# Moving the key-part stores, the bias-part stores and the first head group's key-stack loads from the sync queue to the gpsimd queue

A Trainium2 kernel in raw Bass, reviewed for correctness before it was run.

## The reference

~~~python
import numpy as np
import jax
import jax.numpy as jnp
def _softmax(x, axis=-1):
    return jax.nn.softmax(x, axis=axis)
def _gelu(x):
    return jax.nn.gelu(x, approximate=True)
def _silu(x):
    return jax.nn.silu(x)
def _sigmoid(x):
    return jax.nn.sigmoid(x)
def _layernorm(x, axis=-1, eps=1e-05):
    m = jnp.mean(x, axis=axis, keepdims=True)
    v = jnp.var(x, axis=axis, keepdims=True)
    return (x - m) / jnp.sqrt(v + eps)
def _scatter_add(tgt, idx, src, axis=0):
    return tgt.at[idx].add(src)
def _segment_sum(src, seg, n):
    return jax.ops.segment_sum(src, seg, n)
kernel_name = 'mk_decoder_preln_d1_seqx_r4_97a4d4'
def setup_inputs(seed: int=0):
    np.random.seed(seed)
    _w = jnp.asarray
    def _rec_inputs():
        import jax
        import jax.numpy as jnp
        _rk = jax.random.key(seed)
        x = -0.0003929 + 0.9999 * jax.random.normal(jax.random.fold_in(_rk, 1), (1, 2048, 256), jnp.float32)
        _lenS = 2048 - jax.random.randint(jax.random.fold_in(_rk, 7), (1,), 0, max(1, 2048 // 4) + 1, jnp.int32)
        _lenS2 = 1601 - jax.random.randint(jax.random.fold_in(_rk, 8), (1,), 0, max(1, 1601 // 4) + 1, jnp.int32)
        _ctx_768P = jax.random.normal(jax.random.fold_in(_rk, 11), (1, 16, 192), jnp.float32)
        _ctx_768c = jax.random.dirichlet(jax.random.fold_in(_rk, 511), 0.3 * jnp.ones((16,), jnp.float32), (1, 1601))
        _ctx_768t = jnp.einsum('bsk,bkd->bsd', _ctx_768c, _ctx_768P)
        _ctx_768t = _ctx_768t * jax.lax.rsqrt(jnp.mean(jnp.square(_ctx_768t)) + 1e-12) * 0.953939
        ctx_768 = -0.00055796 + 0.999787 * (_ctx_768t + 0.3 * jax.random.normal(jax.random.fold_in(_rk, 611), (1, 1601, 192), jnp.float32))
        return (x, ctx_768)
    x, ctx_768 = _rec_inputs()
    def _L0_attn_setup():
        import jax, jax.numpy as jnp
        import numpy as np
        import math
        D_MODEL = 256
        HEAD_DIM = 128
        BATCH, SEQ = (4, 1024)
        key = jax.random.key(seed)
        ks = jax.random.split(key, 10)
        s_in = 1.0 / math.sqrt(D_MODEL)
        s_out = 1.0 / math.sqrt(HEAD_DIM)
        x = jax.random.normal(ks[0], (BATCH, SEQ, D_MODEL), dtype=jnp.float32)
        wavelengths = jnp.arange(1, HEAD_DIM + 1, dtype=jnp.float32) * 2.0 * math.pi / HEAD_DIM
        phase_bias = jnp.zeros((HEAD_DIM,), dtype=jnp.float32)
        Wq = jax.random.uniform(ks[1], (HEAD_DIM, D_MODEL), jnp.float32, -s_in, s_in)
        bq = jax.random.uniform(ks[2], (HEAD_DIM,), jnp.float32, -s_in, s_in)
        Wk = jax.random.uniform(ks[3], (HEAD_DIM, D_MODEL), jnp.float32, -s_in, s_in)
        bk = jax.random.uniform(ks[4], (HEAD_DIM,), jnp.float32, -s_in, s_in)
        Wv = jax.random.uniform(ks[5], (HEAD_DIM, D_MODEL), jnp.float32, -s_in, s_in)
        bv = jax.random.uniform(ks[6], (HEAD_DIM,), jnp.float32, -s_in, s_in)
        Wo = jax.random.uniform(ks[7], (D_MODEL, HEAD_DIM), jnp.float32, -s_out, s_out)
        bo = jax.random.uniform(ks[8], (D_MODEL,), jnp.float32, -s_out, s_out)
        return {'x': x, 'wavelengths': wavelengths, 'phase_bias': phase_bias, 'Wq': Wq, 'bq': bq, 'Wk': Wk, 'bk': bk, 'Wv': Wv, 'bv': bv, 'Wo': Wo, 'bo': bo}
    _L0_attn_all = _L0_attn_setup()
    _L0_attn_in = {k: v for k, v in _L0_attn_all.items() if k in ('wavelengths', 'phase_bias', 'Wq', 'bq', 'Wk', 'bk', 'Wv', 'bv', 'Wo', 'bo')}
    del _L0_attn_all
    def _L0_xattn_setup():
        import jax, jax.numpy as jnp
        import numpy as np
        IMAGE_DIM = 256
        TEXT_DIM = 192
        NUM_HEADS = 16
        HEAD_DIM = IMAGE_DIM // NUM_HEADS
        key = jax.random.key(seed)
        ks = jax.random.split(key, 14)
        B, N, M = (4, 1024, 128)
        s_img = 1.0 / np.sqrt(IMAGE_DIM)
        s_txt = 1.0 / np.sqrt(TEXT_DIM)
        s_ff = 1.0 / np.sqrt(2 * IMAGE_DIM)
        return {'x': jax.random.normal(ks[0], (B, N, IMAGE_DIM), jnp.float32), 'y': jax.random.normal(ks[1], (B, M, TEXT_DIM), jnp.float32), 'Wq': jax.random.normal(ks[2], (IMAGE_DIM, IMAGE_DIM), jnp.float32) * s_img, 'bq': jax.random.normal(ks[3], (IMAGE_DIM,), jnp.float32) * s_img, 'Wk': jax.random.normal(ks[4], (TEXT_DIM, IMAGE_DIM), jnp.float32) * s_txt, 'bk': jax.random.normal(ks[5], (IMAGE_DIM,), jnp.float32) * s_txt, 'Wv': jax.random.normal(ks[6], (TEXT_DIM, IMAGE_DIM), jnp.float32) * s_txt, 'bv': jax.random.normal(ks[7], (IMAGE_DIM,), jnp.float32) * s_txt, 'W1': jax.random.normal(ks[8], (IMAGE_DIM, 2 * IMAGE_DIM), jnp.float32) * s_img, 'b1': jax.random.normal(ks[9], (2 * IMAGE_DIM,), jnp.float32) * s_img, 'W2': jax.random.normal(ks[10], (2 * IMAGE_DIM, IMAGE_DIM), jnp.float32) * s_ff, 'b2': jax.random.normal(ks[11], (IMAGE_DIM,), jnp.float32) * s_ff}
    _L0_xattn_all = _L0_xattn_setup()
    _L0_xattn_in = {k: v for k, v in _L0_xattn_all.items() if k in ('Wq', 'bq', 'Wk', 'bk', 'Wv', 'bv', 'W1', 'b1', 'W2', 'b2')}
    del _L0_xattn_all
    def _L0_ffn_setup():
        import jax, jax.numpy as jnp
        import numpy as np
        B, S, D, F, E = (4, 512, 256, 1024, 8)
        key = jax.random.key(seed)
        ks = jax.random.split(key, 7)
        s1 = 1.0 / np.sqrt(D)
        s2 = 1.0 / np.sqrt(F)
        x = jax.random.normal(ks[0], (B, S, D), dtype=jnp.float32)
        W1 = jax.random.uniform(ks[1], (E, D, F), jnp.float32, -s1, s1)
        b1 = jax.random.uniform(ks[2], (E, F), jnp.float32, -s1, s1)
        W2 = jax.random.uniform(ks[3], (E, F, D), jnp.float32, -s2, s2)
        b2 = jax.random.uniform(ks[4], (E, D), jnp.float32, -s2, s2)
        Wr = jax.random.uniform(ks[5], (D, E), jnp.float32, -s1, s1)
        br = jax.random.uniform(ks[6], (E,), jnp.float32, -s1, s1)
        return {'x': x, 'W1': W1, 'b1': b1, 'W2': W2, 'b2': b2, 'Wr': Wr, 'br': br}
    _L0_ffn_all = _L0_ffn_setup()
    _L0_ffn_in = {k: v for k, v in _L0_ffn_all.items() if k in ('W1', 'b1', 'W2', 'b2', 'Wr', 'br')}
    del _L0_ffn_all
    return {'x': x, 'ctx_768': ctx_768, 'L0_attn_wavelengths': _L0_attn_in['wavelengths'], 'L0_attn_phase_bias': _L0_attn_in['phase_bias'], 'L0_attn_Wq': _L0_attn_in['Wq'], 'L0_attn_bq': _L0_attn_in['bq'], 'L0_attn_Wk': _L0_attn_in['Wk'], 'L0_attn_bk': _L0_attn_in['bk'], 'L0_attn_Wv': _L0_attn_in['Wv'], 'L0_attn_bv': _L0_attn_in['bv'], 'L0_attn_Wo': _L0_attn_in['Wo'], 'L0_attn_bo': _L0_attn_in['bo'], 'L0_xattn_Wq': _L0_xattn_in['Wq'], 'L0_xattn_bq': _L0_xattn_in['bq'], 'L0_xattn_Wk': _L0_xattn_in['Wk'], 'L0_xattn_bk': _L0_xattn_in['bk'], 'L0_xattn_Wv': _L0_xattn_in['Wv'], 'L0_xattn_bv': _L0_xattn_in['bv'], 'L0_xattn_W1': _L0_xattn_in['W1'], 'L0_xattn_b1': _L0_xattn_in['b1'], 'L0_xattn_W2': _L0_xattn_in['W2'], 'L0_xattn_b2': _L0_xattn_in['b2'], 'L0_ffn_W1': _L0_ffn_in['W1'], 'L0_ffn_b1': _L0_ffn_in['b1'], 'L0_ffn_W2': _L0_ffn_in['W2'], 'L0_ffn_b2': _L0_ffn_in['b2'], 'L0_ffn_Wr': _L0_ffn_in['Wr'], 'L0_ffn_br': _L0_ffn_in['br']}
def reference(x, ctx_768, L0_attn_wavelengths, L0_attn_phase_bias, L0_attn_Wq, L0_attn_bq, L0_attn_Wk, L0_attn_bk, L0_attn_Wv, L0_attn_bv, L0_attn_Wo, L0_attn_bo, L0_xattn_Wq, L0_xattn_bq, L0_xattn_Wk, L0_xattn_bk, L0_xattn_Wv, L0_xattn_bv, L0_xattn_W1, L0_xattn_b1, L0_xattn_W2, L0_xattn_b2, L0_ffn_W1, L0_ffn_b1, L0_ffn_W2, L0_ffn_b2, L0_ffn_Wr, L0_ffn_br):
    import jax
    import jax.numpy as jnp
    def _L0_attn_ref(x, wavelengths, phase_bias, Wq, bq, Wk, bk, Wv, bv, Wo, bo):
        import jax, jax.numpy as jnp
        import numpy as np
        import math
        D_MODEL = 256
        HEAD_DIM = 128
        BATCH, SEQ = (4, 1024)
        Q = jnp.einsum('bsd,hd->bsh', x, Wq) + bq
        K = jnp.einsum('bsd,hd->bsh', x, Wk) + bk
        V = jnp.einsum('bsd,hd->bsh', x, Wv) + bv
        inv_w = 1.0 / (wavelengths + 1e-08)
        theta_q = Q * inv_w + phase_bias
        theta_k = K * inv_w + phase_bias
        sim = jnp.einsum('bqh,bkh->bqk', jnp.cos(theta_q), jnp.cos(theta_k)) + jnp.einsum('bqh,bkh->bqk', jnp.sin(theta_q), jnp.sin(theta_k))
        weights = jax.nn.softmax(sim / math.sqrt(HEAD_DIM), axis=-1)
        out = jnp.einsum('bqk,bkh->bqh', weights, V)
        return jnp.einsum('bqh,dh->bqd', out, Wo) + bo
    def _L0_xattn_ref(x, y, Wq, bq, Wk, bk, Wv, bv, W1, b1, W2, b2):
        import jax, jax.numpy as jnp
        import numpy as np
        IMAGE_DIM = 256
        TEXT_DIM = 192
        NUM_HEADS = 16
        HEAD_DIM = IMAGE_DIM // NUM_HEADS
        B, N, _ = x.shape
        M = y.shape[1]
        q = (x @ Wq + bq).reshape(B, N, NUM_HEADS, HEAD_DIM)
        k = (y @ Wk + bk).reshape(B, M, NUM_HEADS, HEAD_DIM)
        v = (y @ Wv + bv).reshape(B, M, NUM_HEADS, HEAD_DIM)
        scale = 1.0 / np.sqrt(HEAD_DIM)
        scores = jnp.einsum('bnhd,bmhd->bhnm', q, k) * scale
        attn = jax.nn.softmax(scores, axis=-1)
        out = jnp.einsum('bhnm,bmhd->bnhd', attn, v).reshape(B, N, IMAGE_DIM)
        h = jax.nn.relu(out @ W1 + b1)
        return h @ W2 + b2
    def _L0_ffn_ref(x, W1, b1, W2, b2, Wr, br):
        import jax, jax.numpy as jnp
        import numpy as np
        B, S, D, F, E = (4, 512, 256, 1024, 8)
        b, s, d = x.shape
        e = Wr.shape[1]
        logits = x @ Wr + br
        idx = jnp.argmax(logits, axis=-1)
        probs = jax.nn.softmax(logits, axis=-1)
        gates = jnp.take_along_axis(probs, idx[..., None], axis=-1)[..., 0]
        xf = x.reshape(-1, d)
        idxf = idx.reshape(-1)
        gf = gates.reshape(-1)
        out = jnp.zeros_like(xf)
        for ei in range(e):
            h = jax.nn.gelu(xf @ W1[ei] + b1[ei], approximate=False)
            y = h @ W2[ei] + b2[ei]
            mask = (idxf == ei).astype(xf.dtype)
            out = out + y * (gf * mask)[:, None]
        return out.reshape(b, s, d)
    x = x + _L0_attn_ref(_layernorm(x, axis=-1), L0_attn_wavelengths, L0_attn_phase_bias, L0_attn_Wq, L0_attn_bq, L0_attn_Wk, L0_attn_bk, L0_attn_Wv, L0_attn_bv, L0_attn_Wo, L0_attn_bo)
    x = x + _L0_xattn_ref(_layernorm(x, axis=-1), ctx_768, L0_xattn_Wq, L0_xattn_bq, L0_xattn_Wk, L0_xattn_bk, L0_xattn_Wv, L0_xattn_bv, L0_xattn_W1, L0_xattn_b1, L0_xattn_W2, L0_xattn_b2)
    x = x + _L0_ffn_ref(_layernorm(x, axis=-1), L0_ffn_W1, L0_ffn_b1, L0_ffn_W2, L0_ffn_b2, L0_ffn_Wr, L0_ffn_br)
    return x
_drawn_inputs = setup_inputs
def setup_inputs(seed=0):
    import zlib
    import numpy as np
    out = dict(_drawn_inputs(seed))
    spreads = {'L0_attn_phase_bias': (0.0, 2.0)}
    factors = {'L0_attn_wavelengths': 8.0,
     'L0_attn_Wq': 8.0,
     'L0_attn_bq': 43.484,
     'L0_attn_Wk': 8.0,
     'L0_attn_bk': 64.0,
     'L0_attn_Wv': 6.613,
     'L0_attn_bv': 2.719,
     'L0_attn_Wo': 2.706,
     'L0_xattn_bq': 5.908,
     'L0_xattn_bk': 64.0,
     'L0_ffn_b1': 8.0,
     'L0_ffn_b2': 8.0,
     'L0_ffn_br': 4.907}
    for name, (base, spread) in spreads.items():
        noise = np.random.default_rng([zlib.crc32(name.encode()), seed]).standard_normal(out[name].shape)
        drawn = base * np.exp(spread * noise) if base else spread * noise
        out[name] = jnp.asarray(drawn.astype(out[name].dtype))
    for name, factor in factors.items():
        out[name] = (out[name] * factor).astype(out[name].dtype)
    return out
~~~

## The kernel before

This version passed the check below.

Parts that the change does not touch are left out, as marked.

~~~python
from contextlib import ExitStack
import math
import concourse.bass as bass
from concourse import mybir
F32 = mybir.dt.float32
BF16 = mybir.dt.bfloat16
F16 = mybir.dt.float16
I32 = mybir.dt.int32
U32 = mybir.dt.uint32
ALU = mybir.AluOpType
ACT = mybir.ActivationFunctionType
AX = mybir.AxisListType
ds = bass.ds
P = 128
T = 2048
D = 256
KD = D // P
NT = T // P
QC = 512
NQ = T // QC
TPC = QC // P
HD = 128
S_PAIRS = NT // 2
M = 1601
YD = 192
YC = YD // 2
NH = 16
DH = D // NH
G = 4
NG = NH // G
MT = -(-M // P)
MLAST = M - (MT - 1) * P
VW = DH + 1
F1 = 512
NF1 = F1 // P
E = 8
F = 1024
NF = F // P
NB = (T + E * (P - 1)) // P
KCH = [(0, 400), (400, 400), (800, 400), (1200, 401)]
PARTS_Q = [0, 0, 0, 1, 1, 2]
PARTS_K = [0, 1, 2, 0, 1, 0]
RS = 6 * DH
EPS = 1e-5
TWO_PI = 2.0 * math.pi
C1 = 6.28125
C2 = TWO_PI - C1
MAGIC = 1.5 * 2.0 ** 23
PI_IN = 3.14159250
TAIL_LINKS = 34
LEAST_RECIPROCAL = 1e-30
class Chain:
    def __init__(self, eng, sem):
        self.eng, self.sem, self.base, self.n = eng, sem, 0, 0
    def inc(self, ins):
        self.n += 1
        ins.then_inc(self.sem, 1)
    def wait(self):
        self.eng.wait_ge(self.sem, self.base + self.n)
    def link(self, ins):
        self.inc(ins)
# ... lines 62 to 69 left out
def layer(nc, a, out):
    ctx = ExitStack()
    with ctx:
        def sb(name, shape, dt=F32):
            return ctx.enter_context(nc.sbuf_tensor(name, shape, dt))
        def sem(name):
            return ctx.enter_context(nc.semaphore(name))
        k_parts = nc.dram_tensor("k_parts", [3, D, M], BF16, kind="Internal").ap()
        q_parts = nc.dram_tensor("q_parts", [3, D, T], BF16, kind="Internal").ap()
        b1_parts = nc.dram_tensor("b1_parts", [3, E * F], BF16, kind="Internal").ap()
        x_slots = nc.dram_tensor("x_slots", [NB * P, D], F32, kind="Internal").ap()
        y_slots = nc.dram_tensor("y_slots", [NB * P, D], F32, kind="Internal").ap()
# ... lines 82 to 91 left out
        rows = sb("rows", [P, 2 * D + E])
        b1f = sb("b1f", [P, E * F // P])
        b1s = sb("b1s", [P, 3, E * F // P], BF16)
        ones_b = sb("ones_b", [3, P], BF16)
        w1_x = sb("w1_x", [P, KD, F1])
        wr = sb("wr", [P, KD, E])
        inv_w = sb("inv_w", [P, 2])
        bqk = sb("bqk", [P, 2])
        half_pi = sb("half_pi", [P, 1])
        ksum = sb("ksum", [P, KD, 4])
        kneg = sb("kneg", [P, KD])
        stats = sb("stats", [P, TPC, 6])
        mv = sb("mv", [P, TPC, 2])
        rstd = sb("rstd", [P, TPC])
        nt1 = sb("nt1", [P, TPC])
        nv = sb("nv", [P, TPC])
        rden_x = sb("rden_x", [P, TPC, G])
        rmin = sb("rmin", [P, TPC, G])
        small = sb("small", [P, 2])
        again = sb("again", [P, 1], I32)
        yT = w1e[0:YC, 0:2 * M].rearrange("p (c m) -> p c m", c=2)
        wk_x = w1e[0:YC, 3328:3840].rearrange("p (c n) -> p c n", c=2)
        wv_x = w1e[0:YC, 3840:4352].rearrange("p (c n) -> p c n", c=2)
        wqkv = w1e[:, 4352:5120].rearrange("p (w c n) -> p w c n", w=3, c=KD)
        bo_b = w1e[:, 9984:10240]
        wq_x = w1e[:, 15360:15872].rearrange("p (c n) -> p c n", c=KD)
        wo_s = w1e[:, 15872:16128]
        k_bf = w1e[:, 5120:5120 + 4864].bitcast(BF16)[:, 0:3 * KD * M].rearrange("p (j c m) -> p j c m", j=3, c=KD)
        xo = duo[:, 0:4096].rearrange("p (t n) -> p t n", t=NT)
        kf = duo[:, 0:KD * M].rearrange("p (c m) -> p c m", c=KD)
        b1p = duo[0:3, 0:4096].bitcast(BF16)
        xT = [duo[:, 4096 + 1024 * b:5120 + 1024 * b].rearrange("p (k t) -> p k t", k=KD) for b in range(2)]
        sc_hi = [arena[:, 4096 * w:4096 * w + 2048].bitcast(F16).rearrange("p (c t) -> p c t", c=2) for w in range(2)]
        sc_lo = [arena[:, 4096 * w + 2048:4096 * w + 4096].bitcast(BF16).rearrange("p (c t) -> p c t", c=2) for w in range(2)]
        v_s = arena[:, 8192:10240].rearrange("p (t n) -> p t n", t=NT)
        aT = arena[:, 10240:10752]
        o_raw = arena[:, 10752:11264]
        th = arena[:, 11264:12288].rearrange("p (w n) -> p w n", w=2)
        tn = arena[:, 12288:13312].rearrange("p (w n) -> p w n", w=2)
        acc0 = w1e[:, 12420:13444]
        b1r = w1e[:, 13444:13444 + E * F // P]
        acc = arena[:, 11264:12288]
        acc1 = arena[:, 12288:12800]
        rden = arena[:, 12800:13312]
        turns = arena[:, 13312:13824]
        xn2 = arena[:, 13312:14336].rearrange("p (t n) -> p t n", t=TPC)
        qf = arena[:, 14336:15360].rearrange("p (c n) -> p c n", c=KD)
        zero = duo[:, 4096:4096 + D]
        w2_x = arena[:, 15360:16384].rearrange("p (f n) -> p f n", f=NF1)
        q_bf = w1e[:, 13824:13824 + 1536].bitcast(BF16).rearrange("p (j c n) -> p j c n", j=3, c=KD)
        def stack(base, width):
            return base[0:RS].bitcast(BF16).rearrange("p (h n) -> p h n", h=G)[:, :, 0:width]
        qst = [stack(w1e[:, 8324:12420], T), stack(arena[:, 4096:8192], T), stack(arena[:, 0:4096], T), stack(arena[:, 4096:8192], T)]
        kst = [stack(w1e[:, 5120:8322], M), stack(arena[:, 11396:14598], M), stack(arena[:, 8192:11394], M), stack(arena[:, 11396:14598], M)]
        gp = pbuf[:, :, :].rearrange("p a n -> p (a n)")[:, 0:M]
        gpT = pbuf[:, 2:4, :].rearrange("p a n -> p (a n)")[:, 0:MT * P].rearrange("p (t n) -> p t n", n=P)
        gq, gk = qst[2][:, 0, :], kst[2][:, 0, :]
        def p_slot(i):
            return pbuf[:, i % 4, :] if i < 2 * MT - 2 else duo[:, 4096 + 1024 * (i % 2):5120 + 1024 * (i % 2)]
        oT = arena[:, 14848:14848 + QC]
        w2e = arena[:, :].rearrange("p (e n) -> p e n", e=E)
        w1v = w1e[:, :].rearrange("p (k n) -> p k n", k=KD)
        xn1 = w1e[:, 5120:9216].rearrange("p (t n) -> p t n", n=D)
        xn = pbuf[:, :, :].rearrange("p a (t n) -> p (a t) n", n=D)
        hs = [pbuf[:, b, :] for b in range(2)]
        hT = [pbuf[:, 2 + b, :].rearrange("p (f n) -> p f n", f=NF) for b in range(2)]
        vx = vbuf[:, 0:MT * NH * VW].rearrange("p (t n) -> p t n", t=MT)
        h_x = vbuf[:, 0:NF1 * QC].rearrange("p (f n) -> p f n", f=NF1)
        xn3T = vbuf[:, 2048:3072].rearrange("p (k n) -> p k n", k=KD)
        b2e = vbuf[:, 0:2048]
        xg = [vbuf[:, 2048 + 256 * b:2304 + 256 * b] for b in range(2)]
        xgT = [vbuf[:, 2560 + 256 * b:2816 + 256 * b].rearrange("p (k n) -> p k n", k=KD) for b in range(2)]
        ys = [vbuf[:, 3072 + 256 * b:3328 + 256 * b] for b in range(2)]
        lg, l2, rank, tot, oneh, *incl = [vbuf[:, P * i:P * i + P].rearrange("p (t e) -> p t e", e=E) for i in range(7)]
        VB = MT * NH * VW
        revi = sb("revi", [P, E])
        lmax = sb("lmax", [P, NT])
        gate = sb("gate", [P, NT])
        top = sb("top", [P, NT])
        nb = sb("nb", [P, E])
        cum = [sb(f"cum{i}", [P, E]) for i in range(2)]
        slot_f = sb("slot_f", [P, NT])
        slot = sb("slot", [P, NT], U32)
        bl_i, bl_f = (vbuf[:, VB + 24 * i:VB + 24 * i + 24] for i in range(2))
        bl_c = vbuf[:, 1024:1024 + 24 * E].rearrange("p (b e) -> p b e", e=E)
        bl_e = sb("bl_e", [P, 24], I32)
        yt = xn
        psum = ctx.enter_context(nc.psum_tensor("psum", [P, 8, 512], F32))
        ld_y = sem("ld_y"); ld_small = sem("ld_small"); ld_x = [sem(f"ld_x{q}") for q in range(NQ)]
        ld_ws = sem("ld_ws"); ld_wqkv = sem("ld_wqkv"); ld_w1e = sem("ld_w1e"); ld_w2e = sem("ld_w2e"); ld_b1e = sem("ld_b1e"); ld_b2e = sem("ld_b2e")
        consts = sem("consts"); zero_ok = sem("zero_ok"); zeroed = sem("zeroed")
        dve_own = sem("dve_own"); pool_own = sem("pool_own"); act_own = sem("act_own")
        k_proj = sem("k_proj"); k_evac = sem("k_evac"); k_split = sem("k_split"); k_stored = sem("k_stored")
        v_proj = sem("v_proj"); v_evac = sem("v_evac"); o_clear = sem("o_clear")
        col_ok = sem("col_ok"); xn_ok = sem("xn_ok"); xn_T = sem("xn_T"); xT_ok = sem("xT_ok")
        qkv_mm = sem("qkv_mm"); th_ok = sem("th_ok"); lo_ok = sem("lo_ok"); abs_ok = sem("abs_ok"); v_ok = sem("v_ok"); ones_ok = sem("ones_ok"); ang_ok = sem("ang_ok"); sc_ok = sem("sc_ok")
        bo_added = sem("bo_added")
        s_mm = sem("s_mm"); s_exp = sem("s_exp"); s_pv = sem("s_pv"); s_acc = sem("s_acc"); o_evac = sem("o_evac")
        acc_ok = sem("acc_ok"); den_mm = sem("den_mm"); aT_ok = sem("aT_ok"); wo_mm = sem("wo_mm"); res_ok = sem("res_ok")
        xn2_ok = sem("xn2_ok"); xn2_T = sem("xn2_T"); x2T_ok = sem("x2T_ok"); q_mm = sem("q_mm"); q_ok = sem("q_ok")
        q_split = sem("q_split"); q_stored = sem("q_stored")
        st_k0 = sem("st_k0"); st_q0 = sem("st_q0"); st_ld = [sem(f"st_ld{g}") for g in range(NG)]
        c_mm = sem("c_mm"); c_exp = sem("c_exp"); c_pv = sem("c_pv"); c_evac = sem("c_evac"); c_tr = sem("c_tr"); c_xo = sem("c_xo")
        bad_ok = sem("bad_ok"); bad_mm = sem("bad_mm"); flag_ok = sem("flag_ok")
        m_ld = sem("m_ld"); m_mm = sem("m_mm"); m_max = sem("m_max"); m_exp = sem("m_exp"); m_tr = sem("m_tr")
        m_pT = sem("m_pT"); m_pv = sem("m_pv"); m_out = sem("m_out"); m_red = sem("m_red")
        b2_added = sem("b2_added"); b1_stored = sem("b1_stored")
        f_tr = sem("f_tr"); f_xT = sem("f_xT"); f_h = sem("f_h"); f_relu = sem("f_relu"); f_y = sem("f_y"); f_res = sem("f_res")
        xn3_ok = sem("xn3_ok"); r_tr = sem("r_tr"); r_xT = sem("r_xT"); r_lg = sem("r_lg")
        r_sub = sem("r_sub"); r_exp = sem("r_exp"); r_one = sem("r_one"); r_rank = sem("r_rank"); r_slot = sem("r_slot"); r_blk = sem("r_blk")
        dispatched = sem("dispatched")
        g_ld = [sem(f"g_ld{b}") for b in range(2)]; g_tr = sem("g_tr"); g_xT = sem("g_xT"); g_h = sem("g_h")
        g_act = sem("g_act"); g_ht = sem("g_ht"); g_hTa = sem("g_hTa"); g_hTd = sem("g_hTd"); g_y = sem("g_y"); g_ys = sem("g_ys")
        g_st = [sem(f"g_st{b}") for b in range(2)]
        y_in = [sem(f"y_in{t}") for t in range(NT)]; o_ok = sem("o_ok"); o_st = sem("o_st")
        block = ctx.enter_context(nc.Block())
        BQ, PH, WL, BV = 0, 1, 2, 4
        BK = 3
        XBQ, XBK, XB1 = 5, 7, 9
        b2_b, bv_b, br_b = rows[:, 0:D], rows[:, D:2 * D], rows[:, 2 * D:]
        @block.sync
        def _(sp):
            xv = a["x"].rearrange("b (t p) n -> p (b t) n", p=P)
            for q in range(NQ):
                sp.dma_start(res[:, q * TPC:(q + 1) * TPC, :], xv[:, q * TPC:(q + 1) * TPC, :]).then_inc(ld_x[q], 16)
                if q == 0:
                    sp.dma_start(wqkv, a["wqkv"].rearrange("w (c p) n -> p w c n", c=KD)).then_inc(ld_wqkv, 16)
            sp.wait_ge(zero_ok, 1)
            for b in range(NB):
                sp.dma_start(x_slots[b * P:b * P + P, :], zero).then_inc(zeroed, 16)
            def q_stack(g, r, c0, cn, signal):
                sp.dma_start(qst[g][r * DH:(r + 1) * DH, :, c0:c0 + cn],
                             q_parts[PARTS_Q[r], g * G * DH:(g + 1) * G * DH, c0:c0 + cn].rearrange("(h d) t -> d h t", d=DH)
                             ).then_inc(signal, 16)
            def k_stack(g, r, signal):
                sp.dma_start(kst[g][r * DH:(r + 1) * DH, :, :],
                             k_parts[PARTS_K[r], g * G * DH:(g + 1) * G * DH, :].rearrange("(h d) m -> d h m", d=DH)
                             ).then_inc(signal, 16)
            sp.wait_ge(k_split, 1)
            for j in range(3):
                sp.dma_start(k_parts[j].rearrange("(c p) m -> p c m", c=KD), k_bf[:, j]).then_inc(k_stored, 16)
            for j in range(3):
                sp.dma_start(b1_parts[j].rearrange("(p n) -> p n", p=P), b1s[:, j]).then_inc(b1_stored, 16)
            sp.wait_ge(k_stored, 48)
            for r in range(6):
                k_stack(0, r, st_k0)
            for u in range(NQ):
                sp.wait_ge(q_split, u + 1)
                for j in range(3):
                    sp.dma_start(q_parts[j, :, u * QC:u * QC + QC].rearrange("(c p) t -> p c t", c=KD),
                                 q_bf[:, j]).then_inc(q_stored, 16)
                sp.wait_ge(q_stored, 48 * (u + 1))
                if u:
                    sp.wait_ge(st_q0, 96 * u)
                for r in range(6):
                    q_stack(0, r, u * QC, QC, st_q0)
            for g in range(1, NG):
                if g == 1:
                    sp.wait_ge(q_mm, 2 * NQ)
                    sp.wait_ge(q_split, NQ)
                if g == 3:
                    sp.wait_ge(c_mm, 2 * MT * NQ * 2)
                for r in range(6):
                    k_stack(g, r, st_ld[g])
                    q_stack(g, r, 0, T, st_ld[g])
                if g == 2:
                    sp.wait_ge(c_mm, 2 * MT * NQ)
                    sp.wait_ge(v_proj, MT)
                    for k in range(KD):
                        sp.dma_start(w1v[:, k, :].rearrange("p (e f) -> p e f", e=E),
                                     a["w1"][:, k * P:k * P + P, :].rearrange("e p f -> p e f")).then_inc(ld_w1e, 16)
            sp.wait_ge(flag_ok, 1)
            with sp.If(sp.value_load(again[0:1, 0:1], min_val=0, max_val=P) > 0):
                with sp.Fori(0, NH) as h:
                    sp.wait_ge(m_out, NT * h + 1)
                    for r in range(6):
                        sp.dma_start(gk[r * DH:(r + 1) * DH, :], k_parts[PARTS_K[r], ds(h * DH, DH), :]).then_inc(m_ld, 16)
                        sp.dma_start(gq[r * DH:(r + 1) * DH, :], q_parts[PARTS_Q[r], ds(h * DH, DH), :]).then_inc(m_ld, 16)
                sp.wait_ge(m_pv, NT * NH)
            sp.wait_ge(c_mm, 2 * MT * NQ * NG)
            sp.wait_ge(c_tr, NQ * NG)
            for e in range(E):
                if e == E - 1:
                    sp.wait_ge(f_tr, KD * NQ)
                    sp.wait_ge(b1_stored, 48)
                    sp.dma_start(b1p, b1_parts).then_inc(ld_b1e, 16)
                    sp.wait_ge(f_y, NQ)
                sp.dma_start(w2e[:, e, :].rearrange("p (f n) -> p f n", f=NF),
                             a["w2"][e].rearrange("(f p) n -> p f n", f=NF)).then_inc(ld_w2e, 16)
            sp.wait_ge(r_blk, 1)
            sp.dma_start(b2e, a["b2"].partition_broadcast(P)).then_inc(ld_b2e, 16)
            sp.wait_ge(dispatched, 16 * NT)
            sp.wait_ge(r_lg, NT)
            def load(b, j):
                sp.dma_start(xg[j], x_slots[ds(b * P, P), :]).then_inc(g_ld[j], 16)
            def store(b, j):
                sp.wait_ge(g_ys, b + 1)
                sp.dma_start(y_slots[ds(b * P, P), :], ys[j]).then_inc(g_st[j], 16)
            load(0, 0)
            load(1, 1)
            with sp.Fori(0, (NB - 3) // 2) as i:
                for j in range(2):
                    b = 2 * i + j
                    sp.wait_ge(g_tr, b + 1)
                    load(b + 2, j)
                    store(b, j)
            sp.wait_ge(g_tr, NB - 2)
            load(NB - 1, 0)
            for b in range(NB - 3, NB):
                store(b, b % 2)
            for t in range(NT):
                sp.wait_ge(o_ok, t + 1)
                sp.dma_start(out.rearrange("b (t p) n -> p (b t) n", p=P)[:, t, :], res[:, t, :]).then_inc(o_st, 16)
            sp.wait_ge(o_st, 16 * NT)
        @block.gpsimd
        def _(pool):
            ch = Chain(pool, pool_own)
            pool.memset(zero, 0.0).then_inc(zero_ok, 1)
            pool.memset(half_pi[:, :], math.pi / 2).then_inc(consts, 1)
            pool.memset(ones[:, :], 1.0).then_inc(consts, 1)
            pool.memset(ones_b[:, :], 1.0).then_inc(consts, 1)
            ch.inc(pool.memset(ident[:, :], 0.0))
            ch.inc(pool.memset(tri[:, :], 1.0))
            ch.wait()
            pool.affine_select(out=ident[:, :], in_=ident[:, :], compare_op=ALU.not_equal, fill=1.0, base=0,
                               pattern=[[-1, P]], channel_multiplier=1).then_inc(consts, 1)
            pool.affine_select(out=tri[:, :], in_=tri[:, :], compare_op=ALU.is_gt, fill=0.0, base=0,
                               pattern=[[1, P]], channel_multiplier=-1).then_inc(consts, 1)
            pool.iota(revi[:, :], [[-1, E]], base=E, channel_multiplier=0,
                      allow_small_or_imprecise_dtypes=True).then_inc(consts, 1)
            pool.iota(bl_i[:, :], [[1, 24]], base=0, channel_multiplier=0,
                      allow_small_or_imprecise_dtypes=True).then_inc(consts, 1)
            def low_parts(q):
                for w in range(2):
                    for c, src in ((1, th), (0, tn)):
                        pool.wait_ge(sc_ok, 4 * q + 2 * w + 2 - c)
                        pool.tensor_tensor(sc_lo[w][:, c, q * QC:q * QC + QC], src[:, w], sc_hi[w][:, c, q * QC:q * QC + QC],
                                           ALU.subtract).then_inc(lo_ok, 1)
            def add_bo(q):
                pool.wait_ge(xn_ok, q + 1)
                r = res[:, q * TPC:(q + 1) * TPC, :]
                pool.tensor_tensor(r, r, bo_b.unsqueeze(1).to_broadcast([P, TPC, D]), ALU.add).then_inc(bo_added, 1)
            pool.wait_ge(ld_small, 64)
            for q in range(NQ):
                low_parts(q)
            for q in range(NQ):
                add_bo(q)
            pool.wait_ge(k_evac, 2 * len(KCH))
            ch.link(pool.tensor_tensor(ksum[:, :, 0:2], ksum[:, :, 0:2], ksum[:, :, 2:4], ALU.add))
            ch.link(pool.tensor_tensor(ksum[:, :, 0:1], ksum[:, :, 0:1], ksum[:, :, 1:2], ALU.add))
            ch.link(pool.tensor_scalar(kneg[:, :], ksum[:, :, 0], -1.0 / M, None, ALU.mult))
            for c in range(KD):
                ch.inc(pool.tensor_scalar(kf[:, c], kf[:, c], kneg[:, c:c + 1], None, ALU.add))
            ch.wait()
            pool.wait_ge(xn_T, 2 * NQ)
            ch.link(pool.tensor_copy(k_bf[:, 0], kf[:, :, :]))
            ch.link(pool.tensor_tensor(kf, kf, k_bf[:, 0], ALU.subtract))
            ch.link(pool.tensor_copy(k_bf[:, 1], kf))
            ch.link(pool.tensor_tensor(kf, kf, k_bf[:, 1], ALU.subtract))
            ch.inc(pool.tensor_copy(k_bf[:, 2], kf))
            ch.link(pool.tensor_copy(b1s[:, 0], b1f[:, :]))
            ch.link(pool.tensor_tensor(b1r[:, :], b1f[:, :], b1s[:, 0], ALU.subtract))
            ch.link(pool.tensor_copy(b1s[:, 1], b1r[:, :]))
            ch.link(pool.tensor_tensor(b1r[:, :], b1r[:, :], b1s[:, 1], ALU.subtract))
            pool.tensor_copy(b1s[:, 2], b1r[:, :]).then_inc(k_split, 1)
            pool.wait_ge(xn2_ok, NQ)
            pool.wait_ge(k_split, 1)
            pool.tensor_tensor(res[:, :, :], res[:, :, :], b2_b.unsqueeze(1).to_broadcast([P, NT, D]), ALU.add).then_inc(b2_added, 1)
            pool.wait_ge(zeroed, 16 * NB)
            pool.wait_ge(r_slot, 1)
            for t in range(NT):
                pool.indirect_dma_start(out=x_slots[:, :], out_offset=bass.IndirectOffsetOnAxis(ap=slot[:, t:t + 1], axis=0),
                                        in_=xn[:, t, :], in_offset=None).then_inc(dispatched, 16)
            pool.wait_ge(g_st[0], 16 * ((NB + 1) // 2))
            pool.wait_ge(g_st[1], 16 * (NB // 2))
            for t in range(NT):
                pool.indirect_dma_start(out=yt[:, t, :], out_offset=None, in_=y_slots[:, :],
                                        in_offset=bass.IndirectOffsetOnAxis(ap=slot[:, t:t + 1], axis=0)).then_inc(y_in[t], 16)
        @block.tensor
        def _(pe):
            def bank(i, n=512, p=P):
                return psum[0:p, i, 0:n]
            turn_banks = [(5, 6), (0, 1), (5, 6), (5, 6)]
            qkv_banks = [(7, 5, 6), (2, 3, 4), (7, 5, 6), (7, 5, 6)]
            def turn_x(q):
                pe.wait_ge(xn_ok, q + 1)
                if q >= 2:
                    before = 0 if q == 2 else 2
                    pe.wait_ge(th_ok, 2 * before + 2)
                    pe.wait_ge(v_ok, before + 1)
                for k in range(KD):
                    for t in range(TPC):
                        mm = pe.transpose(psum[:, turn_banks[q][k], t * P:t * P + P], xn1[:, q * TPC + t, k * P:k * P + P], ident[:, :])
                    mm.then_inc(xn_T, 1)
            def qkv(q):
                pe.wait_ge(xT_ok, 2 * q + 2)
                for w in range(2):
                    for k in range(KD):
                        mm = pe.matmul(bank(qkv_banks[q][w]), wqkv[:, w, k, :], xT[q % 2][:, k, :], start=(k == 0), stop=(k == KD - 1))
                    mm.then_inc(qkv_mm, 1)
                for t in range(TPC):
                    for k in range(KD):
                        mm = pe.matmul(psum[:, qkv_banks[q][2], t * P:t * P + P], xT[q % 2][:, k, t * P:t * P + P], wqkv[:, 2, k, :],
                                       start=(k == 0), stop=(k == KD - 1))
                mm.then_inc(qkv_mm, 1)
            def cross_keys(i):
                j, c = i // KD, i % KD
                m0, mn = KCH[j]
                if i == 0:
                    pe.wait_ge(ld_y, 48)
                    pe.wait_ge(th_ok, 2 * NQ)
                    pe.wait_ge(v_ok, NQ)
                if i >= 3:
                    pe.wait_ge(k_evac, i - 2)
                for y in range(2):
                    mm = pe.matmul(bank(5 + i % 3, mn), wk_x[:, y, c * P:c * P + P], yT[:, y, m0:m0 + mn], start=(y == 0), stop=(y == 1))
                mm.then_inc(k_proj, 1)
            def cross_values(t):
                n = P if t < MT - 1 else MLAST
                if t == 0:
                    pe.wait_ge(s_exp, S_PAIRS * NQ)
                if t >= 4:
                    pe.wait_ge(v_evac, t - 3)
                for y in range(2):
                    mm = pe.matmul(bank(t % 4, D, n), yT[:, y, t * P:t * P + n], wv_x[:, y, :], start=(y == 0), stop=(y == 1))
                mm.then_inc(v_proj, 1)
            def scores(u, i):
                n = S_PAIRS * u + i
                if not (isinstance(u, int) and n < 2):
                    pe.wait_ge(s_exp, n - 1)
                if isinstance(u, int) and i % 2 == 0:
                    pe.wait_ge(lo_ok, 4 * (i // 2 + 1))
                for h in range(2):
                    kt = 2 * i + h
                    passes = [(k_, q_, c) for k_, q_ in ((sc_hi, sc_hi), (sc_hi, sc_lo), (sc_lo, sc_hi)) for c in range(2)]
                    for n_, (k_, q_, c) in enumerate(passes):
                        mm = pe.matmul(bank(2 * (i % 2) + h), k_[1][:, c, kt * P:kt * P + P], q_[0][:, c, ds(u * QC, QC)],
                                       start=(n_ == 0), stop=(n_ == len(passes) - 1))
                mm.then_inc(s_mm, 1)
            def pv(u, i):
                n = S_PAIRS * u + i
                pe.wait_ge(s_exp, n + 1)
                if isinstance(u, int) and u == 0 and i % 2 == 0:
                    pe.wait_ge(v_ok, max(i // 2 + 1, 2))
                if i == 0 and not (isinstance(u, int) and u == 0):
                    pe.wait_ge(o_evac, u)
                for h in range(2):
                    kt = 2 * i + h
                    mm = pe.matmul(bank(4), v_s[:, kt, :], pbuf[:, i % 4, h * QC:h * QC + QC], start=(kt == 0), stop=(kt == NT - 1))
                mm.then_inc(s_pv, 1)
            def tail_den(u):
                pe.wait_ge(acc_ok, u + 1)
                pe.matmul(bank(5), ones[:, :], acc1, start=True, stop=True).then_inc(den_mm, 1)
            def tail_wo(u):
                pe.wait_ge(aT_ok, u + 1)
                for t in range(TPC):
                    mm = pe.matmul(psum[:, 6 + t // 2, (t % 2) * D:(t % 2) * D + D], aT[:, t * P:t * P + P], wo_s, start=True, stop=True)
                mm.then_inc(wo_mm, 1)
            def tail_turn(u):
                pe.wait_ge(xn2_ok, u + 1)
                for k in range(KD):
                    for t in range(TPC):
                        mm = pe.transpose(psum[:, 6 + k, t * P:t * P + P], xn2[:, t, k * P:k * P + P], ident[:, :])
                    mm.then_inc(xn2_T, 1)
            def tail_q(u):
                pe.wait_ge(x2T_ok, 2 * u + 2)
                for c in range(KD):
                    for k in range(KD):
                        mm = pe.matmul(bank(5 + c), wq_x[:, k, c * P:c * P + P], xT[0][:, k, :], start=(k == 0), stop=(k == KD - 1))
                    mm.then_inc(q_mm, 1)
            def self_unit(u):
                for i in range(S_PAIRS):
                    if i == S_PAIRS - 1:
                        pe.wait_ge(q_ok, 2 * u)
                    scores(u, i)
                    if i:
                        pv(u, i - 1)
                    else:
                        pv(u - 1, S_PAIRS - 1)
                    if i == 1:
                        tail_den(u - 1)
                    if i == 2:
                        tail_wo(u - 1)
                    if i == 4:
                        tail_turn(u - 1)
                    if i == 5:
                        tail_q(u - 1)
# ... lines 479 to 504 left out
            def c_scores(u, g, qc, t, hf):
# ... lines 506 to 511 left out
                for h in range(2):
                    hh = 2 * hf + h
                    mm = pe.matmul(bank(2 * (i % 3) + h, QC, n), kst[g][:, hh, t * P:t * P + n], qst[g][:, hh, ds(qc * QC, QC)],
                                   start=True, stop=True)
                mm.then_inc(c_mm, 1)
# ... lines 517 to 546 left out
            pe.wait_ge(v_evac, MT)
            pe.wait_ge(st_k0, 96)
            pe.wait_ge(st_q0, 96)
            cross_unit(0, 0, 0, True)
# ... lines 551 to 553 left out
            for g in range(1, NG):
                pe.wait_ge(st_ld[g], 12 * 16)
                cross_unit(NQ * g, g, 0, False)
                with pe.Fori(1, NQ) as qc:
# ... lines 558 to 634 left out
            def expert(b):
                return pe.value_load(bl_e[0:1, ds(b, 1)], min_val=0, max_val=E - 1)
            def g_turn(b, j, half):
                pe.wait_ge(g_ld[j], 16 * (half + 1))
# ... lines 639 to 692 left out
        def _(act):
# ... lines 694 to 778 left out
            def cross_value(t):
                n = P if t < MT - 1 else MLAST
                act.wait_ge(v_proj, t + 1)
                act.copy(vx[0:n, t, :].rearrange("p (h w) -> p h w", w=VW)[:, :, 0:DH],
                         psum[0:n, t % 4, 0:D].rearrange("p (h d) -> p h d", d=DH)).then_inc(v_evac, 1)
            for t in range(10):
                cross_value(t)
# ... lines 786 to 789 left out
            def exp_cross(u):
                for i in range(2 * MT):
# ... lines 792 to 798 left out
                    act.activation(p_slot(i)[0:n, :], psum[0:n, 2 * (i % 3):2 * (i % 3) + 2, :].rearrange("p b n -> p (b n)"),
                                   ACT.Exp, scale=1.0 / math.sqrt(DH)).then_inc(c_exp, 1)
            exp_cross(0)
            with act.Fori(1, NQ * NG) as u:
                exp_cross(u)
            act.wait_ge(flag_ok, 1)
            with act.If(act.value_load(again[0:1, 0:1], min_val=0, max_val=P) > 0):
                with act.Fori(0, NT * NH) as i:
                    act.wait_ge(m_max, i + 1)
                    sc_m = 1.0 / math.sqrt(DH)
                    act.activation(gp[:, 0:1600].rearrange("p (c n) -> p c n", c=4), psum[:, 0:4, 0:400], ACT.Exp,
                                   bias=small[:, 1:2], scale=sc_m).then_inc(m_exp, 1)
# ... lines 811 to 870 left out
        def _(dve):
            ch = Chain(dve, dve_own)
            def rsqrt_norm(src, dst, signal):
                ch.inc(dve.memset(nv[:, :], 0.0))
                for t in range(TPC):
# ... lines 876 to 888 left out
                for t in range(TPC):
                    ins = dve.tensor_scalar(dst[:, t, :], src[:, t, :], mv[:, t, 0:1], rstd[:, t:t + 1], ALU.subtract, ALU.mult)
                    if t < TPC - 1:
                        ch.inc(ins)
                ins.then_inc(signal, 1)
            dve.memset(vx.rearrange("p t (h w) -> p t h w", w=VW)[:, :, :, DH:VW], 1.0).then_inc(ones_ok, 1)
            dve.wait_ge(ld_small, 64)
            ch.link(dve.tensor_scalar(inv_w[:, 1:2], cols[:, WL:WL + 1], 1e-8, None, ALU.add))
# ... lines 897 to 988 left out
            for g in range(NG):
                with dve.Fori(0, NQ) as qc:
# ... lines 991 to 995 left out
                    o_v = psum[:, 7, :].rearrange("p (t h w) -> p t h w", t=TPC, h=G)
                    ch.link(dve.reciprocal(rden_x[:, :, :], o_v[:, :, :, DH]))
                    ch.inc(dve.tensor_tensor(rmin[:, :, :], rmin[:, :, :], rden_x[:, :, :], ALU.min))
                    heads = slice(g * G * DH, (g + 1) * G * DH)
                    ch.link(dve.tensor_tensor(xo[:, ds(qc * TPC, TPC), heads].rearrange("p t (h d) -> p t h d", d=DH),
                                              o_v[:, :, :, 0:DH], rden_x[:, :, :].unsqueeze(3).to_broadcast([P, TPC, G, DH]), ALU.mult))
                    dve.tensor_tensor(xo[:, ds(qc * TPC, TPC), heads], xo[:, ds(qc * TPC, TPC), heads],
                                      bv_b[:, heads].unsqueeze(1).to_broadcast([P, TPC, G * DH]), ALU.add).then_inc(c_xo, 1)
                    ch.leave(NQ)
            ch.wait()
# ... lines 1006 to 1011 left out
            with dve.If(dve.value_load(again[0:1, 0:1], min_val=0, max_val=P) > 0):
                dve.memset(small[:, 0:1], 0.0).then_inc(m_out, 1)
                with dve.Fori(0, NH) as h:
                    with dve.Fori(0, NT) as t:
# ... lines 1016 to 1019 left out
                        dve.wait_ge(m_red, 2 * i + 1)
                        dve.tensor_scalar(small[:, 1:2], small[:, 0:1], -1.0 / math.sqrt(DH), None, ALU.mult).then_inc(m_max, 1)
                        dve.wait_ge(m_pv, i + 1)
                        dve.reciprocal(rden_x[:, 0, 0:1], psum[:, 0, DH:VW]).then_inc(m_red, 1)
                        dve.wait_ge(m_red, 2 * i + 2)
                        dve.scalar_tensor_tensor(out=duo[:, ds(t * D + h * DH, DH)], in0=psum[:, 0, 0:DH], scalar=rden_x[:, 0, 0:1],
                                                 in1=rows[:, ds(D + h * DH, DH)], op0=ALU.mult, op1=ALU.add).then_inc(m_out, 1)
            dve.wait_ge(b2_added, 1)
            def turned(q):
# ... lines 1029 to 1089 left out
            def expert(b):
                return dve.value_load(bl_e[0:1, ds(b, 1)], min_val=0, max_val=E - 1)
            def hidden_turned(b, j):
                dve.wait_ge(g_ht, b + 1)
# ... lines 1094 to 1117 left out
def kernel(**inputs):
# ... lines 1119 to 1137 left out
    for name, x in arrays.items():
        x = np.ascontiguousarray(x)
        feeds[f"in_{name}"] = x
        args[name] = nc.dram_tensor(f"in_{name}", x.shape, mybir.dt.from_np(x.dtype), kind="ExternalInput").ap()
    out = nc.dram_tensor("out_0", (1, T, D), F32, kind="ExternalOutput").ap()
    layer(nc, args, out)
    r = run_bass_kernel_spmd(nc, [feeds], core_ids=[0])
    return r.results[0]["out_0"]
~~~

## The change

The gpsimd engine computes the three-way bf16 split of the cross-attention keys and of the expert biases, so it now also issues the DMAs that store those parts to DRAM and load the key stack of head group 0. `k_stack` becomes a shared helper that takes the issuing engine and leaves the semaphore to the caller. The sync queue is then free to go straight from zeroing `x_slots` to its per-chunk query stores and stack loads, without first waiting for the key split.

~~~diff
--- before.py
+++ after.py
@@ -208,8 +208,11 @@
         BQ, PH, WL, BV = 0, 1, 2, 4
         BK = 3
         XBQ, XBK, XB1 = 5, 7, 9
         b2_b, bv_b, br_b = rows[:, 0:D], rows[:, D:2 * D], rows[:, 2 * D:]
+        def k_stack(eng, g, r):
+            return eng.dma_start(kst[g][r * DH:(r + 1) * DH, :, :],
+                                 k_parts[PARTS_K[r], g * G * DH:(g + 1) * G * DH, :].rearrange("(h d) m -> d h m", d=DH))
         @block.sync
         def _(sp):
             xv = a["x"].rearrange("b (t p) n -> p (b t) n", p=P)
             for q in range(NQ):
@@ -222,20 +225,8 @@
             def q_stack(g, r, c0, cn, signal):
                 sp.dma_start(qst[g][r * DH:(r + 1) * DH, :, c0:c0 + cn],
                              q_parts[PARTS_Q[r], g * G * DH:(g + 1) * G * DH, c0:c0 + cn].rearrange("(h d) t -> d h t", d=DH)
                              ).then_inc(signal, 16)
-            def k_stack(g, r, signal):
-                sp.dma_start(kst[g][r * DH:(r + 1) * DH, :, :],
-                             k_parts[PARTS_K[r], g * G * DH:(g + 1) * G * DH, :].rearrange("(h d) m -> d h m", d=DH)
-                             ).then_inc(signal, 16)
-            sp.wait_ge(k_split, 1)
-            for j in range(3):
-                sp.dma_start(k_parts[j].rearrange("(c p) m -> p c m", c=KD), k_bf[:, j]).then_inc(k_stored, 16)
-            for j in range(3):
-                sp.dma_start(b1_parts[j].rearrange("(p n) -> p n", p=P), b1s[:, j]).then_inc(b1_stored, 16)
-            sp.wait_ge(k_stored, 48)
-            for r in range(6):
-                k_stack(0, r, st_k0)
             for u in range(NQ):
                 sp.wait_ge(q_split, u + 1)
                 for j in range(3):
                     sp.dma_start(q_parts[j, :, u * QC:u * QC + QC].rearrange("(c p) t -> p c t", c=KD),
@@ -251,9 +242,9 @@
                     sp.wait_ge(q_split, NQ)
                 if g == 3:
                     sp.wait_ge(c_mm, 2 * MT * NQ * 2)
                 for r in range(6):
-                    k_stack(g, r, st_ld[g])
+                    k_stack(sp, g, r).then_inc(st_ld[g], 16)
                     q_stack(g, r, 0, T, st_ld[g])
                 if g == 2:
                     sp.wait_ge(c_mm, 2 * MT * NQ)
                     sp.wait_ge(v_proj, MT)
@@ -353,10 +344,17 @@
             ch.link(pool.tensor_tensor(b1r[:, :], b1f[:, :], b1s[:, 0], ALU.subtract))
             ch.link(pool.tensor_copy(b1s[:, 1], b1r[:, :]))
             ch.link(pool.tensor_tensor(b1r[:, :], b1r[:, :], b1s[:, 1], ALU.subtract))
             pool.tensor_copy(b1s[:, 2], b1r[:, :]).then_inc(k_split, 1)
+            pool.wait_ge(k_split, 1)
+            for j in range(3):
+                pool.dma_start(k_parts[j].rearrange("(c p) m -> p c m", c=KD), k_bf[:, j]).then_inc(k_stored, 16)
+            for j in range(3):
+                pool.dma_start(b1_parts[j].rearrange("(p n) -> p n", p=P), b1s[:, j]).then_inc(b1_stored, 16)
+            pool.wait_ge(k_stored, 48)
+            for r in range(6):
+                k_stack(pool, 0, r).then_inc(st_k0, 16)
             pool.wait_ge(xn2_ok, NQ)
-            pool.wait_ge(k_split, 1)
             pool.tensor_tensor(res[:, :, :], res[:, :, :], b2_b.unsqueeze(1).to_broadcast([P, NT, D]), ALU.add).then_inc(b2_added, 1)
             pool.wait_ge(zeroed, 16 * NB)
             pool.wait_ge(r_slot, 1)
             for t in range(NT):
~~~

## The check

The check is the build for the chip, then a run in the instruction-level simulator with its race detector on. The run must end, and the outputs must be finite and agree with the reference within bounds. The ways it can end:

A. it passes
B. a data race: two accesses to the same memory (SBUF, PSUM or DRAM) that nothing orders, a PSUM bank conflict among them
C. a semaphore race: a wait that different increments can meet, or an increment or clear that is not ordered with a wait and can change what the wait sees
D. deadlock or hang: instructions wait on each other for ever, whether the build finds the cycle, the simulator stops, or the run times out
E. NaN or inf turns up in an output or on the way
F. wrong values: finite, but they differ from the reference by more than the check allows
G. a read of memory that was never written or still holds another tile's data, or an access out of bounds
H. the build refuses the kernel: no space, an operand or instruction that the hardware rules do not allow, or a check of the builder such as low-precision accumulation
I. the chip stops the program with an error

## The review, before the run

**What moved.** Sync used to run `wait_ge(k_split, 1)`, the stores and `wait_ge(k_stored, 48)` before its `u` loop. Every later sync DMA therefore came after the key stores had landed. Now only gpsimd waits on `k_stored`, so each later sync access to those bytes needs another ordering path.

**1. `qst[0]` against `k_bf` (least trust).**
- `k_bf` starts at column 5120 of `w1e` and holds 3·2·1601 = 9606 bf16, which is 4803 fp32 columns, so it spans 5120..9923. Part `j=2` occupies 8322..9923.
- `qst[0]` is `stack(w1e[:, 8324:12420], T)`, with 1024 fp32 columns per head. For `u=0`, `q_stack(0, r, 0, QC, st_q0)` writes 8324..8580 for head 0 and 9348..9604 for head 1, on partitions 0..95.
- Both ranges lie inside part 2. Gpsimd writes that part with `tensor_copy(k_bf[:, 2], kf)`, and its DMA reads it with `pool.dma_start(k_parts[j]..., k_bf[:, j])`.
- Before issuing that `q_stack`, sync waits on `zero_ok`, `q_split >= 1` and `q_stored >= 48`. The last covers sync's own `q_parts` stores.
- The gpsimd block is shown whole and never increments `q_split`, so that signal comes from another engine. Gpsimd's signals before the split are `zero_ok`, `consts`, `lo_ok` and `bo_added`, and all of them precede the `k_bf` work.
- The next signals, those of its DMAs apart, are `k_split`, which only gpsimd is seen to wait on, and `b2_added`. The latter needs `xn2_ok >= NQ`, so it cannot stand before `q_split` 1.
- Query chunk 0 depends on keys only as far as `k_proj`/`k_evac`, which feed gpsimd. Nothing visible runs back from `k_stored` to `q_split`. `q_bf` (13824..15360) overlaps neither `k_bf` nor `b1r`, so the splitting engine has no reason to wait there.
- In time, the key stores probably finish well before chunk 0's query tail in self unit 1, so the values may be right. A detector that goes by ordering still sees an unordered write against a read, and a write against a write.

**2. `k_parts` in DRAM.** For `g=1`, sync waits on `q_mm >= 2*NQ` and `q_split >= NQ`, then reads `k_parts`. This is ordered only if the last query tail follows PE's `wait_ge(st_k0, 96)`. The split of ACT's `cross_value` loop at 10 suggests that the tail runs among the value projections, before that wait. This would be a second unordered pair, later than the first. The `g=3` read is covered, because sync has by then waited on `c_mm`.

**Checked and safe.**
- `kst[0]` (5120..8322) overwrites parts 0 and 1 of `k_bf`. Gpsimd orders this itself with `pool.wait_ge(k_stored, 48)`.
- `k_split` comes from the last copy, after the chain's links, so the added `pool.wait_ge(k_split, 1)` covers every `k_bf` and `b1s` write.
- Counts: `k_stored` 3·16 = 48, `b1_stored` 48, `st_k0` 6·16 = 96 against PE's 96, `st_ld[g]` 12·16. Each semaphore keeps a single issuing queue.
- `xn1` also shares columns with `k_bf`. Gpsimd still waits on `xn_T >= 2*NQ`.
- `b1_parts` is read by sync only after `b1_stored >= 48`.
- The `w1` load over `w1e` follows `c_mm >= 2*MT*NQ`, hence PE's `st_k0` wait, hence the key stores.
- Deadlock: gpsimd's new waits depend only on its own copies and DMAs. Sync lost two waits and gained none. `xn2_ok` does not need gpsimd's later work.
- Removing the second `k_split` wait before the `b2` add is harmless, since the same wait now stands earlier on the same engine.
- Build rules: these are plain bf16-to-bf16 copies with no transpose. The Trainium skill's DMA page allows them from gpsimd. `k_stack` keeps partitions in dim 0, and shapes are unchanged.
- Numerics are unchanged.

**Chances.** A 11%, B 81%, C 2%, D 1%, E 1%, F 2%, G 1%, H 1%, I 0%.

Forecast: B

## The result

The version failed with a data race.

~~~text
RaceCondition: Single-core race (core 0)
WRITE(w1e) without proper synchronization with prior op READ(w1e) that updates k_stored to 48, but this WRITE only waited on k_stored >= 0. Both are SDMA packets (numbered per (queue, engine) ring, over the whole run, in the order their producers registered them): prior is packets on SWDGE queue 0 (qPoolDynamic) engines 0,1,2,3,4,5,6,7,8,9,10,11,12,13,14,15 (#2 on engine 0); current is packets on HWDGE queue of SP (qSPDynamicHW) engines 0,1,2,3,4,5,6,7,8,9,10,11,12,13,14,15 (#31 on engine 0): different DMA queues, and nothing but a waited semaphore orders packets across queues. Remedy: wait th [cut]
Prior Instruction I-430 :  PL DMACopy out=[dt.bfloat16@k_parts_set+819712:[[1601, 128], [204928, 2], [1, 1601]]] in=[dt.bfloat16@w1e_set+16644:[[32768, 128], [1601, 2], [1, 1601]]] queue=qPoolDynamic mode=Copy oob_is_err=True cce_op=AluOpType.bypass single_packet=False ant_dge_precooked=False  update:S[k_stored]+=16
Current Instruction I-86 :  SP DMACopy wait:S[q_stored]>=48 out=[dt.bfloat16@w1e_set+16648:[[32768, 16], [2048, 4], [1, 512]]] in=[dt.bfloat16@q_parts_set:[[2048, 16], [32768, 4], [1, 512]]] queue=qSPDynamicHW mode=Copy oob_is_err=True cce_op=AluOpType.bypass single_packet=False ant_dge_precooked=True  update:S[st_q0]+=16
  Fi
~~~

## The repair

A later version passed the same check. Against the failing version:

~~~diff
--- before.py
+++ after.py
@@ -228,18 +228,20 @@
                              ).then_inc(signal, 16)
             for u in range(NQ):
                 sp.wait_ge(q_split, u + 1)
                 for j in range(3):
                     sp.dma_start(q_parts[j, :, u * QC:u * QC + QC].rearrange("(c p) t -> p c t", c=KD),
                                  q_bf[:, j]).then_inc(q_stored, 16)
                 sp.wait_ge(q_stored, 48 * (u + 1))
                 if u:
                     sp.wait_ge(st_q0, 96 * u)
+                else:
+                    sp.wait_ge(k_stored, 48)
                 for r in range(6):
                     q_stack(0, r, u * QC, QC, st_q0)
             for g in range(1, NG):
                 if g == 1:
                     sp.wait_ge(q_mm, 2 * NQ)
                     sp.wait_ge(q_split, NQ)
                 if g == 3:
                     sp.wait_ge(c_mm, 2 * MT * NQ * 2)
                 for r in range(6):
~~~

## Why

**The pair in the message.** Both instructions can be identified by arithmetic.

- The prior, I-430, writes `k_parts_set+819712`. That is 2·256·1601, so it is the store of part `j=2` from gpsimd's `pool.dma_start(k_parts[j]..., k_bf[:, j])`.
- It reads `w1e_set+16644`, counted in bf16. `k_bf` starts at 2·5120 = 10240, and part 2 begins 2·2·1601 = 6404 further, which gives 16644. The part ends at 19846.
- The current, I-86, writes `w1e_set+16648` = 2·8324, the base of `qst[0]`. It covers 16 partitions, 4 heads with a step of 2048, and 512 columns, and reads `q_parts` from offset 0. It is `q_stack(0, r, u * QC, QC, st_q0)` with `u=0`, `r=0`.
- Head 0 writes 16648..17160 and head 1 writes 18696..19208. Both ranges lie inside part 2.

**How the order was lost.** Before the change, sync issued the key stores and ran `sp.wait_ge(k_stored, 48)` before its `u` loop. That wait protected `kst[0]`, which overwrites the first two parts. By program order it also protected every later sync DMA, including the first `q_stack` over part 2.

The change moved the wait to gpsimd together with the stores. There it still orders `k_stack(pool, 0, r)`. It no longer orders sync's first `q_stack`; sync meets it only later and indirectly, through `st_k0`, PE and `c_mm`.

For `u=0`, sync now waits on `q_split` 1 and on `q_stored` 48, which counts sync's own stores to `q_parts`. Neither says that gpsimd's DMA has finished reading `k_bf[:, 2]`. Hence the message's "this WRITE only waited on k_stored >= 0", with the read on `qPoolDynamic` and the write on `qSPDynamicHW`.

**The repair.** The two lines that matter are `else:` and `sp.wait_ge(k_stored, 48)`, placed just before the `q_stack` loop and taken only at `u=0`. `k_stored` receives 3·16 = 48 increments in all, so 48 means that all three stores are complete.

Later trips need no further wait, because sync issues them in program order after this one. The wait follows the `q_parts` stores, so sync may still issue those before the keys are stored.

This is a cure and does not merely silence the check. The overwrite is now issued only after the read has completed. It also orders the earlier `tensor_copy(k_bf[:, 2], kf)` before the query data, through `k_split` and the store itself. The repair contains no other change, and the version with it passed.

**Not settled.** The part of the message that is shown names one pair, so it does not show whether the `k_parts` reads for `g=1` were also unordered. With the repair they come after the same wait on sync. The run also does not show whether the two transfers overlapped in time or whether any value came out wrong.

## On a chip

It could do harm on a chip: the Trainium skill's page "DMA: Bandwidth & Descriptors" says that only a completion semaphore orders one DMA after another, and none stood between these two DMAs. If the query write came early, by the code's layout, query values would be stored as the third part of the keys for some columns on partitions 0..95, or the key split would overwrite query data, and the attention scores would be wrong with no error raised. Whether the timing on a chip would ever let that happen is not shown.

## The review in hindsight

The forecast was right, and its first suspicion is the pair that the tool reported. The deciding step was to work out that part 2 of `k_bf` occupies columns 8322..9923 of `w1e` and that `qst[0]` begins at 8324. The review then listed each wait that sync passes before the first `q_stack` and found none that gpsimd's stores feed. It also looked for an indirect route and, in the code shown, found nothing that gpsimd signals after the split on which `q_split` depends. The code that raises `q_split` is left out, so that step rested on what is visible, and the tool's message bears it out.

The remark that the stores "probably finish well before chunk 0's query tail" is a guess about timing that no run settles, and the forecast did not rest on it. The second pair, on `k_parts`, was rightly kept conditional on where the last query tail stands; the run says nothing about it.

## What to carry to other kernels

When a DMA and its completion wait move from one engine's queue to another, list everything that the old queue issued after that wait. Each item was ordered by it, whether or not the wait was written for that item. Compute the column ranges of all views on the shared buffer, because here a wait placed for the key stack also guarded the query stack that overlaps the third key part. A wait on the new engine does not by itself cover DMAs issued by the old one, so check that each of them has its own wait on the completion semaphore, or another chain of waits that leads back to it, before it reuses the bytes.
